# A change to a kernel

A Trainium2 kernel in raw Bass. Each change is traced through the code before it is run; then its result is given, and at the end why.

## The inputs

From the reference program:

~~~python
kernel_name = 'mk_adj_resnorm_d2_adj_r2_ad8b26'
_drawn_inputs = setup_inputs
def setup_inputs(seed: int=0):
    np.random.seed(seed)
    _w = jnp.asarray
    def _rec_inputs():
        import jax
        import jax.numpy as jnp
        _gk = jax.random.key(seed)
        x = -9.806e-05 + 1 * jax.random.normal(jax.random.fold_in(_gk, 1), (4096, 64), jnp.float32)
        _a = jax.random.bernoulli(jax.random.fold_in(_gk, 2), 0.000976562, (4096, 4096))
        _a = jnp.logical_or(_a, jnp.swapaxes(_a, -1, -2))
        _a = jnp.logical_or(_a, jnp.eye(4096, dtype=bool))
        adj = _a.astype(jnp.int32)
        return (x, adj)
    x, adj = _rec_inputs()
    def _L0_gnn_setup():
        import jax, jax.numpy as jnp
        import numpy as np
        ALPHA = 0.2
        NEG_BIG = -9000000000000000.0
        key = jax.random.key(seed)
        k1, k2, k3, k4, k5 = jax.random.split(key, 5)
        N, M, F_in, F_out = (4096, 4096, 64, 64)
        item_embs = jax.random.normal(k1, (N, F_in), dtype=jnp.float32)
        entity_embs = jax.random.normal(k2, (M, F_in), dtype=jnp.float32)
        adj = jax.random.randint(k3, (N, M), 0, 2, dtype=jnp.int32)
        W = jax.random.normal(k4, (F_in, F_out), dtype=jnp.float32)
        a = jax.random.normal(k5, (2 * F_out, 1), dtype=jnp.float32)
        return {'item_embs': item_embs, 'entity_embs': entity_embs, 'adj': adj, 'W': W, 'a': a}
    _L0_gnn_all = _L0_gnn_setup()
    _L0_gnn_in = {k: v for k, v in _L0_gnn_all.items() if k in ('entity_embs', 'W', 'a')}
    del _L0_gnn_all
    def _L1_gnn_setup():
        import jax, jax.numpy as jnp
        import numpy as np
        N = 6144
        IN_C = 64
        OUT_C = 64
        NEG_INF = -1000000000.0
        key = jax.random.key(seed)
        k1, k2, k3, k4 = jax.random.split(key, 4)
        x = jax.random.normal(k1, (N, IN_C), dtype=jnp.float32)
        edge_index = jax.random.randint(k2, (N, N), 0, 2, dtype=jnp.int32)
        weight_w = jax.random.normal(k3, (IN_C, OUT_C), dtype=jnp.float32) * (1.0 / np.sqrt(IN_C))
        weight_a = jax.random.normal(k4, (2 * OUT_C, 1), dtype=jnp.float32) * (1.0 / np.sqrt(OUT_C))
        bias = jnp.zeros((OUT_C,), dtype=jnp.float32)
        return {'x': x, 'edge_index': edge_index, 'weight_w': weight_w, 'weight_a': weight_a, 'bias': bias}
    _L1_gnn_all = _L1_gnn_setup()
    _L1_gnn_in = {k: v for k, v in _L1_gnn_all.items() if k in ('weight_w', 'weight_a', 'bias')}
    del _L1_gnn_all
    return {'x': x, 'adj': adj, 'L0_gnn_entity_embs': _L0_gnn_in['entity_embs'], 'L0_gnn_W': _L0_gnn_in['W'], 'L0_gnn_a': _L0_gnn_in['a'], 'L1_gnn_weight_w': _L1_gnn_in['weight_w'], 'L1_gnn_weight_a': _L1_gnn_in['weight_a'], 'L1_gnn_bias': _L1_gnn_in['bias']}
def setup_inputs(seed=0):
    import zlib
    import numpy as np
    out = dict(_drawn_inputs(seed))
    spreads = {'L1_gnn_bias': (0.0, 0.1)}
    factors = {}
    for name, (base, spread) in spreads.items():
        noise = np.random.default_rng([zlib.crc32(name.encode()), seed]).standard_normal(out[name].shape)
        drawn = base * np.exp(spread * noise) if base else spread * noise
        out[name] = jnp.asarray(drawn.astype(out[name].dtype))
    for name, factor in factors.items():
        out[name] = (out[name] * factor).astype(out[name].dtype)
    return out
~~~

## The kernel

This version passes the check below. Parts that the changes do not touch are left out, as marked.

~~~python
from contextlib import ExitStack
import concourse.bass as bass
from concourse import mybir
F32 = mybir.dt.float32
BF16 = mybir.dt.bfloat16
FP8 = mybir.dt.float8e4
I8 = mybir.dt.int8
I32 = mybir.dt.int32
ALU = mybir.AluOpType
ACT = mybir.ActivationFunctionType
AX = mybir.AxisListType
P = 128
ALPHAS = (0.2, 0.01)
LN_EPS = 1e-5
ONE_AS_INT8, HALF_AS_INT8 = 56.0, 48.0
MASK_MARGIN = 60.0
WIDTHS = ((4, 8, 8, 8, 4), (4, 8, 8, 8, 4))
SEEDS = ((22, 28, 28, 22, 4), (28, 18, 18, 10, 0))
def build(nc, x, adj, E, W0, a0, W1, a1, bias, out):
    N, F = x.shape
    F1 = F + 1
    G = 32
    JT = N // P
    chunks = [(l, sum(w[:c]), w[c]) for l, w in enumerate(WIDTHS) for c in range(len(w))]
    NCH = len(chunks)
    NC = len(WIDTHS[0])
    assert all(sum(w) == JT for w in WIDTHS)
    RT = max(max(w) for w in WIDTHS)
    CW = RT * P
    HALF = N // 2
    Q = 4
    QW = N // Q
    BY_ACT = WIDTHS[0][0] + WIDTHS[0][1]
    AHEAD = 2 * (WIDTHS[0][0] + 1)
    EARLY_J = 10
    SEED_AHEAD = 2
    LAG = 2
    SETUP_AT = 3
    GT = 4
    PB = 3
    ZB = 3
    BANK = 512
    FIRSTS = (0, NC)
    LASTS = (NC - 1, NCH - 1)
    u_scr = nc.dram_tensor("u_row_scratch", [N], BF16, kind="Internal").ap()
    s_scr = nc.dram_tensor("S_rows_scratch", [2, N], F32, kind="Internal").ap()
    with ExitStack() as ctx:
        def sb(name, shape, dt=F32):
            return ctx.enter_context(nc.sbuf_tensor(name, shape, dt))
        def sem(name):
            return ctx.enter_context(nc.semaphore(name))
        v = sb("v", [P, JT, N], FP8)
        v_bytes = v[:, :, :].bitcast(I8)
        adj_in = sb("adj_in", [P, 2, HALF], I32)
        u_row = sb("u_row", [P, N], BF16)
        S_row = sb("S_row", [P, 2, CW])
        Pm = sb("Pm", [P, PB, CW])
        VE = sb("VE", [P, JT, F])
        X = sb("X", [P, JT, F1])
        junk = sb("junk", [P, 2, 5 * N // 16], I8)
        D = sb("D", [P, 2, RT, P], BF16)
# ... lines 62 to 89 left out
        flag = sb("flag", [P, 2, RT])
# ... lines 91 to 94 left out
        ext = sb("ext", [P, 3])
        g3 = sb("g3", [P, 3])
        uoff = sb("uoff", [P, 2])
        tmin, halfR, Alo1, Alo2, Alo, K = (sb(n, [P, 1]) for n in ("tmin", "halfR", "Alo1", "Alo2", "Alo", "K"))
        tanh_bias = sb("tanh_bias", [P, 1])
        acol = sb("acol", [F, 4])
        prod = Pm[:, 0:2, :].rearrange("p a b -> p (a b)").rearrange("p (n f) -> p n f", f=F)
# ... lines 102 to 108 left out
        zps = ctx.enter_context(nc.psum_tensor("zps", [P, ZB, CW], F32))
        acc = ctx.enter_context(nc.psum_tensor("acc", [P, 2, BANK], F32))
        w_loaded, b_loaded, e_loaded, x_loaded = sem("w_loaded"), sem("b_loaded"), sem("e_loaded"), sem("x_loaded")
        adj_landed = [sem("adj_landed0"), sem("adj_landed1")]
        S_landed = [sem("S_landed0"), sem("S_landed1")]
        u_landed = [sem(f"u_landed{c}") for c in range(NC)]
        scr_written, out_written = sem("scr_written"), sem("out_written")
# ... lines 116 to 124 left out
        uS_ready, uS_turned, rows_saved = sem("uS_ready"), sem("uS_turned"), sem("rows_saved")
        colsum_done, tot_done, totrep_saved = sem("colsum_done"), sem("tot_done"), sem("totrep_saved")
        totW_done, totW_saved = sem("totW_done"), sem("totW_saved")
        tanh_done, compared, max_done, D_ready = sem("tanh_done"), sem("compared"), sem("max_done"), sem("D_ready")
        turned, z_done, exp_done, pv_done = sem("turned"), sem("z_done"), sem("exp_done"), sem("pv_done")
        seed_done = sem("seed_done")
        acc_saved, proj_done, o_saved = sem("acc_saved"), sem("proj_done"), sem("o_saved")
# ... lines 132 to 137 left out
        def layer(C):
            return chunks[C][0]
        def R(C):
            return chunks[C][2]
        def xcols(C):
            return slice(chunks[C][1], chunks[C][1] + chunks[C][2])
        def rows(C):
            return slice(chunks[C][1] * P, (chunks[C][1] + chunks[C][2]) * P)
        def written(event):
            return 32 * min(event, NC - 1) + 16 * (event == NC)
        def early(q):
            n = chunks[NC - 1][1]
            if q == Q - 1:
                return slice(n * P, N)
            return slice(q * n // (Q - 1) * P, (q + 1) * n // (Q - 1) * P)
        def u_of(q):
            return [c for c in range(NC) if early(q).start < rows(c).stop and rows(c).start < early(q).stop]
        users = []
        for C in range(NCH):
            for J in range(JT):
                if C in FIRSTS:
                    users += [("totals", layer(C))] * (J == 2) + [("totals W", layer(C))] * (J == 5)
                else:
                    users += [("sums", C - 1)] * (J == 4) + [("rows", C - 1)] * (J == 22 and layer(C) == 0)
                users += [("step", JT * C + J)]
            if C in LASTS:
                users += [("sums", C)]
# ... lines 165 to 167 left out
        def buf(what, number):
            return place[what, number] % ZB
        def wait_buf(eng, what, number):
            n = place[what, number]
            if n >= ZB:
                what, number = users[n - ZB]
                eng.wait_ge({"step": exp_done, "sums": o_saved, "rows": rows_saved, "totals": totrep_saved,
                             "totals W": totW_saved, "u": u_saved}[what],
                            {"rows": number + 2, "u": JT // GT + 1}.get(what, number + 1))
        seeded_steps = set()
        for C in range(NCH):
# ... lines 179 to 185 left out
        def seeded(k):
            return k in seeded_steps
        def seeds(k):
            return sum(seeded(i) for i in range(k))
        def wait_v(eng, H):
            if H < 2 * BY_ACT:
                eng.wait_ge(tanh_done, H + 1)
            else:
                eng.wait_ge(compared, H + 1 - 2 * BY_ACT)
        def wait_S(eng, C):
            if C < 2:
                eng.wait_ge(S_first_landed[C], 16)
            else:
                eng.wait_ge(S_landed[C % 2], 16 * (C // 2))
        def group_tiles(C):
            return 2 if R(C) > 4 else 1
        def pieces_before(C):
            return Q * sum(R(c) for c in range(C))
        def u_bank(g):
            z = g // 2 % 2 if g < JT // GT else buf("u", NC - 1)
            return zps[:, z, g % 2 * BANK:(g % 2 + 1) * BANK]
        def udiag(g):
            return D[:, g // 2 % 2, g % 2 * GT:(g % 2 + 1) * GT, :]
        def stored(C):
            return 16 * (C - NC + 1)
        def halves_at(C, J):
            if C + 1 >= NC:
                return []
            first, end = max(AHEAD, 2 * chunks[C + 1][1]), 2 * (chunks[C + 1][1] + R(C + 1))
            return [h for h in range(first, end) if (h - first) * 27 // (end - first) == J]
        def pieces_at(C, J):
            if C + 1 == NC:
                n = (Q - 2) * R(NC)
                return [(i, i % R(NC), i // R(NC)) for i in range(n) if EARLY_J + i * (JT - EARLY_J) // n == J]
            if C + 1 == NCH:
                return []
            n = Q * R(C + 1)
            return [(i, i // Q, i % Q) for i in range(n) if i * 29 // n + 1 == J]
        def chain(eng, sem_, count):
            def link(ins):
                count[0] += 1
                ins.then_inc(sem_, 1)
                eng.wait_ge(sem_, count[0])
            return link
        @block.sync
        def _(sp):
            def load_half(H):
                if H >= 2:
                    wait_v(sp, H - 2)
                sp.dma_start(adj_in[:, H % 2, :], adj[H // 2 * P:(H // 2 + 1) * P, H % 2 * HALF:(H % 2 + 1) * HALF])\
                    .then_inc(adj_landed[H % 2], 16)
            def load_S(C):
                if C >= 2:
                    sp.wait_ge(z_done, JT * (C - 1) - seeds(JT * (C - 1)))
                    sp.wait_ge(seed_done, seeds(JT * (C - 1)))
                sp.dma_start(S_row[:, C % 2, 0:R(C) * P], s_scr[layer(C):layer(C) + 1, rows(C)]
                             .broadcast_to([P, R(C) * P])).then_inc(S_landed[C % 2], 16)
            def store_rows(C):
                sp.wait_ge(rows_saved, C + 2)
                if C < NC - 1:
                    sp.dma_start(u_scr[rows(C)].rearrange("(n m) -> n m", m=P), rowsU[0:R(C), :])\
                        .then_inc(scr_written, 16)
                sp.dma_start(s_scr[1, rows(C)].rearrange("(n m) -> n m", m=P), rowsS[0:R(C), :])\
                    .then_inc(scr_written, 16)
# ... lines 250 to 252 left out
            def store_out(C):
                sp.wait_ge(new_done, C + 1)
                sp.dma_start(out[rows(C), :].rearrange("(r p) f -> p r f", p=P), tB[:, 0:R(C), :])\
                    .then_inc(out_written, 16)
            sp.dma_start(wraw[:, 0, :], W0).then_inc(w_loaded, 16)
            for k in range(2):
                sp.dma_start(acol[:, k:k + 1], a0[k * F:(k + 1) * F, :]).then_inc(w_loaded, 16)
            sp.dma_start(VE[:, :, :], E.rearrange("(n p) f -> p n f", p=P)).then_inc(e_loaded, 16)
            for H in range(AHEAD):
                load_half(H)
            for C in range(NCH):
                for J in range(JT):
                    for H in halves_at(C, J):
                        load_half(H)
                if C == NC - 1:
                    sp.wait_ge(max_done, pieces_before(NC))
                    sp.wait_ge(scr_written, written(NC - 2))
                    for c in range(NC - 2):
                        load_u(c)
# ... lines 272 to 275 left out
                    store_rows(NC - 1)
                    sp.wait_ge(scr_written, written(NC))
                    load_S(NC + 1)
                elif 1 <= C < NC:
                    store_rows(C - 1)
                    load_S(C + 1)
                elif NC < C < NCH - 1:
                    load_S(C + 1)
                if C > NC:
                    store_out(C - 1)
            store_out(NCH - 1)
            sp.wait_ge(out_written, stored(NCH - 1))
        def epilogue(eng, ns, link, C, sums=None, squares=None, inverse=None, scores=None):
            n = R(C)
            b3 = [P, n, F]
            xs = X[:, xcols(C), 0:F]
            h, tAf, tBf = o[:, 0:n, 0:F], tA[:, 0:n, 0:F], tB[:, 0:n, :]
            def per_row(t):
                return t.unsqueeze(2).broadcast_to(b3)
            def per_feature(t):
                return t.unsqueeze(1).broadcast_to(b3)
            eng.wait_ge(totW_saved, layer(C) + 1)
            eng.wait_ge(proj_done, C + 1)
            eng.wait_ge(D_ready, C + 1)
            link(ns.tensor_tensor(tA[:, 0:n, :], flag[:, C % 2, 0:n].unsqueeze(2).broadcast_to([P, n, F1]),
                                  totW[:, :].unsqueeze(1).broadcast_to([P, n, F1]), ALU.mult))
            eng.wait_ge(o_saved, C + 1)
            ns.tensor_tensor(o[:, 0:n, :], o[:, 0:n, :], tA[:, 0:n, :], ALU.add).then_inc(flag_added, 1)
            if C in LASTS:
                reciprocal(C)
            eng.wait_ge(rden_done, C + 1)
            link(ns.tensor_tensor(h, h, per_row(rden[:, 0:n]), ALU.mult))
            if C == 0:
                eng.wait_ge(x_loaded, 16)
            link(ns.tensor_tensor(tBf, h, xs, ALU.add))
            if layer(C) == 0:
                ns.tensor_scalar(tAf, tBf, 0.0, -3.0e38, ALU.min, ALU.max).then_inc(min_done, 1)
                eng.wait_ge(min_done, C + 1)
                link(ns.tensor_tensor(tBf, tBf, tAf, ALU.subtract))
                link(ns.tensor_tensor(tBf, tBf, xs, ALU.add))
                eng.wait_ge(elu_done, C + 1)
                link(ns.tensor_scalar(h, h, 1.0, -1.0, ALU.mult, ALU.add))
                ns.tensor_tensor(tBf, tBf, h, ALU.add).then_inc(y_done, 1)
            else:
                if C == NC:
                    eng.wait_ge(b_loaded, 16)
                ns.tensor_tensor(tBf, tBf, per_feature(bias_bc[:, :]), ALU.add).then_inc(y_done, 1)
            if C in LASTS:
                sums(C)
            eng.wait_ge(tot1_done, C + 1)
            link(ns.tensor_scalar(mean[:, 0:n], tot1[:, 0:n], -1.0 / F, 0.0, ALU.mult, ALU.add))
            link(ns.tensor_tensor(tBf, tBf, per_row(mean[:, 0:n]), ALU.add))
            ns.tensor_tensor(tAf, tBf, tBf, ALU.mult).then_inc(sq_done, 1)
            (squares if C in LASTS else inverse)(C)
            eng.wait_ge(rstd_done, C + 1)
            ns.tensor_tensor(xs if layer(C) == 0 else tBf, tBf, per_row(rstd[:, 0:n]), ALU.mult).then_inc(new_done, 1)
            if layer(C) == 0:
                eng.wait_ge(new_done, C + 1)
                ns.tensor_tensor(tAf, xs, per_feature(wbc[:, 2, :]), ALU.mult).then_inc(sprod_done, 1)
                ns.tensor_tensor(tBf, xs, per_feature(wbc[:, 3, :]), ALU.mult).then_inc(tprod_done, 1)
                if C in LASTS:
                    scores(C)
        def reciprocal(C):
            nc.vector.wait_ge(flag_added, C + 1)
            nc.vector.reciprocal(rden[:, 0:R(C)], o[:, 0:R(C), F]).then_inc(rden_done, 1)
        @block.gpsimd
        def _(pool):
            link = chain(pool, pool_chain, [0])
            g = nc.gpsimd
            g.memset(identf[:, :], 0.0).then_inc(ident_done, 1)
            g.memset(W1p[:, :], 0.0).then_inc(memsets, 1)
            g.memset(totW[:, F:F1], float(N)).then_inc(memsets, 1)
            g.memset(ones[:, :], 1.0).then_inc(memsets, 1)
            g.memset(onesb[:, :], 1.0).then_inc(memsets, 1)
            for tiles, byte, value in ((slice(0, BY_ACT), ONE_AS_INT8, 1.0), (slice(BY_ACT, JT), HALF_AS_INT8, 0.5)):
                g.memset(u_unit[:, tiles], 1.0 / byte).then_inc(memsets, 1)
                g.memset(g_unit[:, tiles], 1.0 / value).then_inc(memsets, 1)
            g.memset(mhalf[:, :], -0.5).then_inc(memsets, 1)
            g.memset(X[:, :, F:F1], 1.0).then_inc(memsets, 1)
            pool.wait_ge(ident_done, 1)
            g.affine_select(out=identf[:, :], in_=identf[:, :], compare_op=ALU.not_equal, fill=1.0,
                            base=0, pattern=[[-1, P]], channel_multiplier=1).then_inc(ident_done, 1)
            def inverse(C):
                pool.wait_ge(tot2_done, C + 1)
                link(g.tensor_scalar(var[:, 0:R(C)], tot2[:, 0:R(C)], 1.0 / F, LN_EPS, ALU.mult, ALU.add))
                g.tensor_tensor(rstd[:, 0:R(C)], var[:, 0:R(C)], mhalf[:, 0:R(C)], ALU.pow).then_inc(rstd_done, 1)
            def extremes(l):
                pool.wait_ge(ext_done, l + 1)
                g.partition_all_reduce(g3[:, :], ext[:, :], P, bass.bass_isa.ReduceOp.max).then_inc(g3_done, 1)
            pool.wait_ge(wbc_saved, 1)
            pool.wait_ge(x_loaded, 16)
            g.tensor_tensor(xprod, X[:, :, 0:F], wbc[:, 0, :].unsqueeze(1).broadcast_to([P, JT, F]), ALU.mult)\
                .then_inc(xprod_done, 1)
            extremes(0)
            pool.wait_ge(rows_saved, 1)
            pool.dma_start(s_scr[0, :].rearrange("(n m) -> n m", m=P), rowsS[:, :]).then_inc(S_first_written, 16)
            pool.wait_ge(S_first_written, 16)
            for C in range(2):
                pool.dma_start(S_row[:, C, 0:R(C) * P], s_scr[0:1, rows(C)].broadcast_to([P, R(C) * P]))\
                    .then_inc(S_first_landed[C], 16)
            pool.wait_ge(memsets, 5)
            pool.wait_ge(W1p_loaded, 48)
            for half in range(2):
                at, cols = slice(half * F, half * F + F - 1), slice(half * F1, half * F1 + F)
                link(g.tensor_tensor(W1p[at, cols], W1p[at, cols], W1_first[at, :], ALU.subtract))
            for half in range(2):
                g.tensor_copy(W1p[:, half * F1 + F:(half + 1) * F1], identf[:, (half + 1) * F - 1:(half + 1) * F])\
                    .then_inc(W1p_done, 1)
            for C in range(NCH):
                if C in LASTS:
                    inverse(C)
                else:
                    epilogue(pool, g, link, C, inverse=inverse)
                if C == NC - 1:
                    extremes(1)
        @block.scalar
        def _(act):
# ... lines 393 to 403 left out
            act.dma_start(bias_bc[:, :], bias.rearrange("(one f) -> one f", one=1).broadcast_to([P, F]))\
                .then_inc(b_loaded, 16)
            def convert(H):
                act.wait_ge(adj_landed[H % 2], 16 * (H // 2 + 1))
                a.activation(v[:, H // 2, H % 2 * HALF:(H % 2 + 1) * HALF], adj_in[:, H % 2, :], ACT.Tanh,
                             bias=tanh_bias[:, :], scale=40.0, saturate=False).then_inc(tanh_done, 1)
            def save_rows(C):
                act.wait_ge(uS_turned, C + 2)
                if C:
                    act.wait_ge(scr_written, written(C))
                else:
                    act.wait_ge(S_first_written, 16)
                if C < NC - 1:
                    a.activation(rowsU[0:R(C), :], zps[0:R(C), buf("rows", C), 0:P], ACT.Copy)
                a.activation(rowsS[0:R(C), :], zps[0:R(C), buf("rows", C), BANK:BANK + P], ACT.Copy)\
                    .then_inc(rows_saved, 1)
            def save_u(g, sl):
                act.wait_ge(uspread_done, g + 1)
                a.activation(u_row[:, sl], u_bank(g)[:, 0:sl.stop - sl.start], ACT.Copy).then_inc(u_saved, 1)
            def save_totals(l):
                act.wait_ge(tot_done, l + 1)
                a.activation(totrep, zps[0:F, buf("totals", l), 0:1].broadcast_to([F, P]), ACT.Copy)\
                    .then_inc(totrep_saved, 1)
            def save_totals_W(l):
                act.wait_ge(totW_done, l + 1)
                if l:
                    act.wait_ge(flag_added, NC)
                a.activation(totW[:, 0:F], zps[:, buf("totals W", l), 0:F], ACT.Copy)\
                    .then_inc(totW_saved, 1)
            def save_acc(C):
                act.wait_ge(pv_done, JT * (C + 1))
                if 1 <= C <= NC:
                    act.wait_ge(uS_ready, C + 1)
                if C > NC:
                    act.wait_ge(out_written, stored(C - 1))
                w, n = R(C) // 2 * P, group_tiles(C)
                sums = a.activation(acc_sums[:, 0:w], acc[:, 0, 0:w], ACT.Copy)
                if layer(C):
                    sums.then_inc(acc_saved, 1)
                    return
                groups = R(C) // n * G
                a.activation(acc_dens[0:groups, 0:n * P], acc[0:groups, 1, 0:n * P], ACT.Copy)\
                    .then_inc(acc_saved, 1)
            def save_o(C):
                act.wait_ge(proj_done, C + 1)
                if C:
                    act.wait_ge(new_done, C)
                h, n = R(C) // 2, group_tiles(C)
                groups = R(C) // n
                z = zps[:, buf("sums", C), :]
                if layer(C):
                    for s in range(2):
                        last = a.activation(o[:, s * h:(s + 1) * h, :], z[:, 0:h * 2 * P]
                                            .rearrange("p (r c) -> p r c", c=2 * P)[:, :, s * F1:(s + 1) * F1], ACT.Copy)
                    last.then_inc(o_saved, 1)
                    return
                for s in range(2):
                    a.activation(o[:, s * h:(s + 1) * h, 0:F], z[:, 0:h * P]
                                 .rearrange("p (r s f) -> p s r f", s=2, f=F)[:, s], ACT.Copy)
                a.activation(o[:, 0:R(C), F].rearrange("p (q r) -> p r q", r=n),
                             z[:, BANK:BANK + 4 * n].rearrange("p (r q) -> p r q", q=4)[:, :, 0:groups],
                             ACT.Copy).then_inc(o_saved, 1)
            def elu_exp(C):
                act.wait_ge(min_done, C + 1)
                a.activation(o[:, 0:R(C), 0:F], tA[:, 0:R(C), 0:F], ACT.Exp).then_inc(elu_done, 1)
            act.wait_ge(bias_set, 1)
            for H in range(SETUP_AT):
                convert(H)
            for g in range(JT // GT):
                save_u(g, slice(g * GT * P, (g + 1) * GT * P))
            for H in range(SETUP_AT, AHEAD):
                convert(H)
            for C in range(NCH):
                act.wait_ge(ebias_done, 3 * (layer(C) + 1))
                wait_S(act, C)
                for J in range(JT):
                    k = JT * C + J
                    if C not in FIRSTS:
                        if J == 2:
                            save_acc(C - 1)
                        if J == 5:
                            save_o(C - 1)
                        if J == 10 and layer(C) == 0:
                            elu_exp(C - 1)
                        if J == 23 and layer(C) == 0:
                            save_rows(C - 1)
                    elif J == 3:
                        save_totals(layer(C))
                    elif J == 6:
                        save_totals_W(layer(C))
                    for H in halves_at(C, J):
                        if H < 2 * BY_ACT:
                            convert(H)
                    for n in seeds_at.get(k, []):
                        wait_buf(act, "step", n)
                        a.activation(zps[:, buf("step", n), 0:R(C) * P], S_row[:, C % 2, 0:R(C) * P], ACT.Relu,
# ... lines 500 to 518 left out
        def _(dve):
# ... lines 520 to 542 left out
            def scalars(l):
# ... lines 544 to 553 left out
                link(d.tensor_scalar(tmin[:, :], g3[:, 1:2], -1.0, None, ALU.mult))
                if l == 0:
                    link(d.tensor_scalar(uoff[:, 0:1], g3[:, 1:2], 1.0, None, ALU.add))
                link(d.tensor_tensor(halfR[:, :], g3[:, 0:1], g3[:, 1:2], ALU.add))
                link(d.tensor_scalar(halfR[:, :], halfR[:, :], 0.5, MASK_MARGIN, ALU.mult, ALU.add))
                link(d.tensor_scalar(Alo1[:, :], g3[:, 2:3], -(1.0 - al), None, ALU.mult))
                link(d.scalar_tensor_tensor(Alo2[:, :], g3[:, 0:1], -al, Alo1[:, :], ALU.mult, ALU.add))
                link(d.scalar_tensor_tensor(Alo[:, :], g3[:, 0:1], -1.0, Alo2[:, :], ALU.mult, ALU.min))
                link(d.tensor_tensor(K[:, :], Alo[:, :], halfR[:, :], ALU.subtract))
                if l:
                    dve.wait_ge(exp_done, JT * NC)
                d.tensor_scalar(ntau_col[:, :], t_col[:, :], al - 1.0, None, ALU.mult).then_inc(ebias_done, 1)
                d.tensor_scalar(ebias[:, 0, :], t_col[:, :], al, K[:, 0:1], ALU.mult, ALU.add).then_inc(ebias_done, 1)
                d.tensor_scalar(ebias[:, 1, :], t_col[:, :], K[:, 0:1], None, ALU.add).then_inc(ebias_done, 1)
            def column_totals(l):
                V = (VE, X)[l]
                d.tensor_reduce(colsum, V[:, :, 0:F].rearrange("p n f -> p f n"), AX.X, ALU.add).then_inc(colsum_done, 1)
            def compare(H):
                dve.wait_ge(adj_landed[H % 2], 16 * (H // 2 + 1))
                d.tensor_scalar(v[:, H // 2, H % 2 * HALF:(H % 2 + 1) * HALF], adj_in[:, H % 2, :], 0.0, 0.5,
                                ALU.is_gt, ALU.subtract, saturate=False).then_inc(compared, 1)
            def row_max(C, n, r, q):
                at = pieces_before(C) + n
                rt = chunks[C][1] + r
                cols = slice(q * QW, (q + 1) * QW)
                if layer(C) == 0:
                    wait_v(dve, 2 * rt + q // 2)
                if C == 0:
                    dve.wait_ge(u_saved, (q + 1) * QW // (GT * P))
                if C == NC:
                    cols = early(q)
                    for c in u_of(q):
                        if c < NC - 1:
                            dve.wait_ge(u_landed[c], 16)
                        else:
                            dve.wait_ge(u_saved, JT // GT + 1)
                if at >= 2:
                    dve.wait_ge(max_done, at - 1)
                d.tensor_tensor_reduce(out=junk[:, at % 2, 0:cols.stop - cols.start],
                                       in0=v_bytes[:, rt, cols], in1=u_row[:, cols], scale=1.0, scalar=-3.0e38,
                                       op0=ALU.mult, op1=ALU.max, accum_out=um[:, r, q:q + 1]).then_inc(max_done, 1)
            def diagonals(C):
# ... lines 596 to 606 left out
                if C >= 2:
                    dve.wait_ge(flag_added, C - 1)
                    dve.wait_ge(turned, JT * (C - 1))
                link(d.tensor_scalar(flag[:, C % 2, 0:n], um8_, 0.0, 1.0, ALU.is_lt, ALU.mult))
                for r in range(n):
                    last = d.tensor_scalar(D[:, C % 2, r, :], identb[:, :], g8[:, r:r + 1], None, ALU.mult)
                last.then_inc(D_ready, 1)
            def spread_u(g, u, n):
                if g >= GT:
# ... lines 616 to 618 left out
            def sums(C):
                dve.wait_ge(y_done, C + 1)
                d.tensor_reduce(tot1[:, 0:R(C)], tB[:, 0:R(C), :], AX.X, ALU.add).then_inc(tot1_done, 1)
            def squares(C):
                dve.wait_ge(sq_done, C + 1)
                d.tensor_reduce(tot2[:, 0:R(C)], tA[:, 0:R(C), 0:F], AX.X, ALU.add).then_inc(tot2_done, 1)
            def scores(C):
                xc = xcols(C)
                dve.wait_ge(sprod_done, C + 1)
                link(d.tensor_reduce(s_col[:, xc], tA[:, 0:R(C), 0:F], AX.X, ALU.add))
                dve.wait_ge(tprod_done, C + 1)
                link(d.tensor_reduce(t_col[:, xc], tB[:, 0:R(C), :], AX.X, ALU.add))
                dve.wait_ge(uS_turned, C + 1)
                d.tensor_scalar(uS[:, 0, 0:R(C)], t_col[:, xc], uoff[:, 1:2], None, ALU.add)
                d.tensor_scalar(uS[:, 1, 0:R(C)], s_col[:, xc], -(1.0 - ALPHAS[1]), None, ALU.mult)\
                    .then_inc(uS_ready, 1)
# ... lines 635 to 647 left out
            for C in range(NCH):
                wait_S(dve, C)
                nxt = C + 1
                for J in range(JT):
                    k = JT * C + J
                    if C not in FIRSTS:
                        if J == 7:
                            reciprocal(C - 1)
                        if J == 13:
                            sums(C - 1)
                        if J == 17:
                            squares(C - 1)
                        if J == 21 and layer(C) == 0:
                            scores(C - 1)
                    if not seeded(k):
                        dve.wait_ge(turned, k + 1)
                        z = zps[:, buf("step", k), 0:R(C) * P]
                        d.scalar_tensor_tensor(z, S_row[:, C % 2, 0:R(C) * P], tau_col[:, J:J + 1], z,
                                               ALU.max, ALU.add).then_inc(z_done, 1)
                    if J == 1 and C in FIRSTS:
                        column_totals(layer(C))
                    for H in halves_at(C, J):
                        if H >= 2 * BY_ACT:
                            compare(H)
                    for n, r, q in pieces_at(C, J):
                        row_max(nxt, n, r, q)
                    if J == JT - 2 and nxt < NCH and nxt != NC:
# ... lines 675 to 688 left out
        def _(pe):
# ... lines 690 to 701 left out
            def turn_rows(C):
                pe.wait_ge(uS_ready, C + 2)
                wait_buf(pe, "rows", C)
                z, n = buf("rows", C), R(C)
                if C < NC - 1:
                    t.transpose(zps[0:n, z, 0:P], uS[:, 0, 0:n], identf[:, :])
                t.transpose(zps[0:n, z, BANK:BANK + P], uS[:, 1, 0:n], identf[:, :]).then_inc(uS_turned, 1)
# ... lines 709 to 716 left out
            def totals(l):
                pe.wait_ge(colsum_done, l + 1)
                wait_buf(pe, "totals", l)
                t.matmul(zps[0:F, buf("totals", l), 0:1], colsum, ones[:, 0:1], start=True, stop=True)\
                    .then_inc(tot_done, 1)
# ... lines 722 to 726 left out
            def project(C):
                pe.wait_ge(acc_saved, C + 1)
                wait_buf(pe, "sums", C)
                z = buf("sums", C)
                if layer(C):
                    pe.wait_ge(W1p_done, 2)
                    for r in range(R(C) // 2):
                        last = t.matmul(zps[:, z, r * 2 * P:r * 2 * P + 2 * F1], acc_sums[:, r * P:(r + 1) * P],
                                        W1p[:, :], start=True, stop=True)
                    last.then_inc(proj_done, 1)
                    return
                for r in range(R(C) // 2):
                    t.matmul(zps[:, z, r * P:(r + 1) * P], acc_sums[:, r * P:(r + 1) * P],
                             identf[:, :], start=True, stop=True)
                n, groups = group_tiles(C), R(C) // group_tiles(C)
                for r in range(n):
                    last = t.matmul(zps[:, z, BANK + r * 4:BANK + r * 4 + groups],
                                    acc_dens[0:groups * G, r * P:(r + 1) * P], pick[0:groups * G, 0:groups],
                                    start=True, stop=True)
                last.then_inc(proj_done, 1)
            def product(k):
                C, J = k // JT, k % JT
# ... lines 749 to 754 left out
                V, w = (VE[:, J, :], X[:, J, 1:F1])[layer(C)], R(C) // 2 * P
                first, end = J == 0, J == JT - 1
                for s in range(2):
                    last = t.matmul(acc[s * F:(s + 1) * F, 0, 0:w], V, Pm[:, k % PB, s * w:(s + 1) * w],
                                    start=first, stop=end)
                if layer(C):
                    last.then_inc(pv_done, 1)
                    return
                w = group_tiles(C) * P
# ... lines 764 to 777 left out
            for C in range(NCH):
                pe.wait_ge(D_ready, C + 1)
                for J in range(JT):
                    k = JT * C + J
                    if C not in FIRSTS:
                        if J == 4:
                            project(C - 1)
                        if J == 22 and layer(C) == 0:
                            turn_rows(C - 1)
                    elif J == 2:
                        totals(layer(C))
# ... lines 789 to 809 left out
_INS = ["x", "adj", "L0_gnn_entity_embs", "L0_gnn_W", "L0_gnn_a", "L1_gnn_weight_w", "L1_gnn_weight_a", "L1_gnn_bias"]
def kernel(**inputs):
    import numpy as _np
    import concourse.bacc as _bacc
    from concourse.bass_utils import run_bass_kernel_spmd as _run
    nc = _bacc.Bacc("TRN2", target_bir_lowering=False, num_devices=1)
    arrays, args = {}, []
    for name in _INS:
        a = _np.ascontiguousarray(inputs[name])
        arrays[f"in_{name}"] = a
        args.append(nc.dram_tensor(f"in_{name}", a.shape, mybir.dt.from_np(a.dtype), kind="ExternalInput").ap())
    out = nc.dram_tensor("out", inputs["x"].shape, F32, kind="ExternalOutput").ap()
# ... lines 822 to 825 left out
~~~

## The check

Each version is built for the chip and then run in the instruction-level simulator with its race detector on. The run must end, and the outputs must be finite and agree with the reference within bounds. A version can fail by a data race, a semaphore race, a deadlock, NaN or inf, wrong values, a read of memory that it has not written, or a refusal by the build. The simulator fills memory that was never written with NaN and refuses most reads of bytes that still belong to an earlier tile. The race detector takes semaphore waits and drains, with what follows from them, as order. Queue order serves between TensorE's matmuls and transposes, except in the row-tile case below; on another engine it does not order a compute instruction's write after an earlier compute instruction's read, whatever the distance. It also counts as data races, when nothing orders them, two engines on one PSUM bank and 32-partition quadrant, reads included; two matmuls from different row tiles of one tiling mode into one bank and quadrant; and two Pool instructions in which different Q7 cores both read or both write the same 16 partitions, the cores being counted from each operand's start partition. A wait on an engine's compute instruction covers its earlier compute instructions. Most reads of SBUF or PSUM bytes last written under another tensor's name are refused, padding included.

## Change 1, to the kernel above

~~~diff
--- before.py
+++ after.py
@@ -1,4 +1,5 @@
 from contextlib import ExitStack
+from itertools import islice
 import concourse.bass as bass
 from concourse import mybir
 F32 = mybir.dt.float32
@@ -12,10 +13,11 @@
 P = 128
 ALPHAS = (0.2, 0.01)
 LN_EPS = 1e-5
-ONE_AS_INT8, HALF_AS_INT8 = 56.0, 48.0
-MASK_MARGIN = 60.0
+ONE_AS_INT8 = 56.0
+FP8_OF_BYTE_1 = 2.0 ** -9
+MASK_MARGIN = 120.0
 WIDTHS = ((4, 8, 8, 8, 4), (4, 8, 8, 8, 4))
-SEEDS = ((22, 28, 28, 22, 4), (28, 18, 18, 10, 0))
+SEEDS = ((29, 20, 20, 12, 4), (28, 20, 21, 10, 0))
 def build(nc, x, adj, E, W0, a0, W1, a1, bias, out):
     N, F = x.shape
     F1 = F + 1
@@ -30,15 +32,17 @@
     HALF = N // 2
     Q = 4
     QW = N // Q
-    BY_ACT = WIDTHS[0][0] + WIDTHS[0][1]
-    AHEAD = 2 * (WIDTHS[0][0] + 1)
+    BY_ACT = WIDTHS[0][0]
+    PRE = (0, 10, 8, 4)
     EARLY_J = 10
+    SOON, LATE = (7, 10, 13, 17, 21, 22, 23), (12, 14, 18, 23, 27, 28, 29)
     SEED_AHEAD = 2
     LAG = 2
     SETUP_AT = 3
     GT = 4
     PB = 3
     ZB = 3
+    AB = 3
     BANK = 512
     FIRSTS = (0, NC)
     LASTS = (NC - 1, NCH - 1)
@@ -51,7 +55,7 @@
             return ctx.enter_context(nc.semaphore(name))
         v = sb("v", [P, JT, N], FP8)
         v_bytes = v[:, :, :].bitcast(I8)
-        adj_in = sb("adj_in", [P, 2, HALF], I32)
+        adj_in = sb("adj_in", [P, AB, HALF], I32)
         u_row = sb("u_row", [P, N], BF16)
         S_row = sb("S_row", [P, 2, CW])
         Pm = sb("Pm", [P, PB, CW])
@@ -95,7 +99,7 @@
         ext = sb("ext", [P, 3])
         g3 = sb("g3", [P, 3])
         uoff = sb("uoff", [P, 2])
-        tmin, halfR, Alo1, Alo2, Alo, K = (sb(n, [P, 1]) for n in ("tmin", "halfR", "Alo1", "Alo2", "Alo", "K"))
+        tmin, fullR, Alo1, Alo2, Alo, K = (sb(n, [P, 1]) for n in ("tmin", "fullR", "Alo1", "Alo2", "Alo", "K"))
         tanh_bias = sb("tanh_bias", [P, 1])
         acol = sb("acol", [F, 4])
         prod = Pm[:, 0:2, :].rearrange("p a b -> p (a b)").rearrange("p (n f) -> p n f", f=F)
@@ -109,7 +113,7 @@
         zps = ctx.enter_context(nc.psum_tensor("zps", [P, ZB, CW], F32))
         acc = ctx.enter_context(nc.psum_tensor("acc", [P, 2, BANK], F32))
         w_loaded, b_loaded, e_loaded, x_loaded = sem("w_loaded"), sem("b_loaded"), sem("e_loaded"), sem("x_loaded")
-        adj_landed = [sem("adj_landed0"), sem("adj_landed1")]
+        adj_landed = [sem(f"adj_landed{b}") for b in range(AB)]
         S_landed = [sem("S_landed0"), sem("S_landed1")]
         u_landed = [sem(f"u_landed{c}") for c in range(NC)]
         scr_written, out_written = sem("scr_written"), sem("out_written")
@@ -125,7 +129,7 @@
         uS_ready, uS_turned, rows_saved = sem("uS_ready"), sem("uS_turned"), sem("rows_saved")
         colsum_done, tot_done, totrep_saved = sem("colsum_done"), sem("tot_done"), sem("totrep_saved")
         totW_done, totW_saved = sem("totW_done"), sem("totW_saved")
-        tanh_done, compared, max_done, D_ready = sem("tanh_done"), sem("compared"), sem("max_done"), sem("D_ready")
+        tanh_done, clamped, max_done, D_ready = sem("tanh_done"), sem("clamped"), sem("max_done"), sem("D_ready")
         turned, z_done, exp_done, pv_done = sem("turned"), sem("z_done"), sem("exp_done"), sem("pv_done")
         seed_done = sem("seed_done")
         acc_saved, proj_done, o_saved = sem("acc_saved"), sem("proj_done"), sem("o_saved")
@@ -152,13 +156,15 @@
             return slice(q * n // (Q - 1) * P, (q + 1) * n // (Q - 1) * P)
         def u_of(q):
             return [c for c in range(NC) if early(q).start < rows(c).stop and rows(c).start < early(q).stop]
+        def epilogue_at(C):
+            return LATE if 1 <= C < NC - 1 else SOON
         users = []
         for C in range(NCH):
             for J in range(JT):
                 if C in FIRSTS:
                     users += [("totals", layer(C))] * (J == 2) + [("totals W", layer(C))] * (J == 5)
                 else:
-                    users += [("sums", C - 1)] * (J == 4) + [("rows", C - 1)] * (J == 22 and layer(C) == 0)
+                    users += [("sums", C - 1)] * (J == 4) + [("rows", C - 1)] * (J == epilogue_at(C)[5] and layer(C) == 0)
                 users += [("step", JT * C + J)]
             if C in LASTS:
                 users += [("sums", C)]
@@ -191,7 +197,7 @@
             if H < 2 * BY_ACT:
                 eng.wait_ge(tanh_done, H + 1)
             else:
-                eng.wait_ge(compared, H + 1 - 2 * BY_ACT)
+                eng.wait_ge(clamped, H + 1 - 2 * BY_ACT)
         def wait_S(eng, C):
             if C < 2:
                 eng.wait_ge(S_first_landed[C], 16)
@@ -208,11 +214,8 @@
             return D[:, g // 2 % 2, g % 2 * GT:(g % 2 + 1) * GT, :]
         def stored(C):
             return 16 * (C - NC + 1)
-        def halves_at(C, J):
-            if C + 1 >= NC:
-                return []
-            first, end = max(AHEAD, 2 * chunks[C + 1][1]), 2 * (chunks[C + 1][1] + R(C + 1))
-            return [h for h in range(first, end) if (h - first) * 27 // (end - first) == J]
+        def halves_of(C):
+            return range(2 * chunks[C][1], 2 * (chunks[C][1] + R(C)))
         def pieces_at(C, J):
             if C + 1 == NC:
                 n = (Q - 2) * R(NC)
@@ -230,10 +233,10 @@
         @block.sync
         def _(sp):
             def load_half(H):
-                if H >= 2:
-                    wait_v(sp, H - 2)
-                sp.dma_start(adj_in[:, H % 2, :], adj[H // 2 * P:(H // 2 + 1) * P, H % 2 * HALF:(H % 2 + 1) * HALF])\
-                    .then_inc(adj_landed[H % 2], 16)
+                if H >= AB:
+                    wait_v(sp, H - AB)
+                sp.dma_start(adj_in[:, H % AB, :], adj[H // 2 * P:(H // 2 + 1) * P, H % 2 * HALF:(H % 2 + 1) * HALF])\
+                    .then_inc(adj_landed[H % AB], 16)
             def load_S(C):
                 if C >= 2:
                     sp.wait_ge(z_done, JT * (C - 1) - seeds(JT * (C - 1)))
@@ -258,11 +261,12 @@
             for k in range(2):
                 sp.dma_start(acol[:, k:k + 1], a0[k * F:(k + 1) * F, :]).then_inc(w_loaded, 16)
             sp.dma_start(VE[:, :, :], E.rearrange("(n p) f -> p n f", p=P)).then_inc(e_loaded, 16)
-            for H in range(AHEAD):
+            for H in range(2 * (WIDTHS[0][0] + WIDTHS[0][1])):
                 load_half(H)
             for C in range(NCH):
-                for J in range(JT):
-                    for H in halves_at(C, J):
+                if 1 <= C < NC - 1:
+                    load_S(C + 1)
+                    for H in halves_of(C + 1):
                         load_half(H)
                 if C == NC - 1:
                     sp.wait_ge(max_done, pieces_before(NC))
@@ -278,14 +282,13 @@
                     load_S(NC + 1)
                 elif 1 <= C < NC:
                     store_rows(C - 1)
-                    load_S(C + 1)
                 elif NC < C < NCH - 1:
                     load_S(C + 1)
                 if C > NC:
                     store_out(C - 1)
             store_out(NCH - 1)
             sp.wait_ge(out_written, stored(NCH - 1))
-        def epilogue(eng, ns, link, C, sums=None, squares=None, inverse=None, scores=None):
+        def epilogue(eng, ns, link, C, sums=None, squares=None, inverse=None, scores=None, between=None):
             n = R(C)
             b3 = [P, n, F]
             xs = X[:, xcols(C), 0:F]
@@ -303,6 +306,8 @@
             ns.tensor_tensor(o[:, 0:n, :], o[:, 0:n, :], tA[:, 0:n, :], ALU.add).then_inc(flag_added, 1)
             if C in LASTS:
                 reciprocal(C)
+            if between:
+                between()
             eng.wait_ge(rden_done, C + 1)
             link(ns.tensor_tensor(h, h, per_row(rden[:, 0:n]), ALU.mult))
             if C == 0:
@@ -310,6 +315,8 @@
             link(ns.tensor_tensor(tBf, h, xs, ALU.add))
             if layer(C) == 0:
                 ns.tensor_scalar(tAf, tBf, 0.0, -3.0e38, ALU.min, ALU.max).then_inc(min_done, 1)
+                if between:
+                    between()
                 eng.wait_ge(min_done, C + 1)
                 link(ns.tensor_tensor(tBf, tBf, tAf, ALU.subtract))
                 link(ns.tensor_tensor(tBf, tBf, xs, ALU.add))
@@ -322,10 +329,14 @@
                 ns.tensor_tensor(tBf, tBf, per_feature(bias_bc[:, :]), ALU.add).then_inc(y_done, 1)
             if C in LASTS:
                 sums(C)
+            if between:
+                between()
             eng.wait_ge(tot1_done, C + 1)
             link(ns.tensor_scalar(mean[:, 0:n], tot1[:, 0:n], -1.0 / F, 0.0, ALU.mult, ALU.add))
             link(ns.tensor_tensor(tBf, tBf, per_row(mean[:, 0:n]), ALU.add))
             ns.tensor_tensor(tAf, tBf, tBf, ALU.mult).then_inc(sq_done, 1)
+            if between:
+                between()
             (squares if C in LASTS else inverse)(C)
             eng.wait_ge(rstd_done, C + 1)
             ns.tensor_tensor(xs if layer(C) == 0 else tBf, tBf, per_row(rstd[:, 0:n]), ALU.mult).then_inc(new_done, 1)
@@ -347,7 +358,7 @@
             g.memset(totW[:, F:F1], float(N)).then_inc(memsets, 1)
             g.memset(ones[:, :], 1.0).then_inc(memsets, 1)
             g.memset(onesb[:, :], 1.0).then_inc(memsets, 1)
-            for tiles, byte, value in ((slice(0, BY_ACT), ONE_AS_INT8, 1.0), (slice(BY_ACT, JT), HALF_AS_INT8, 0.5)):
+            for tiles, byte, value in ((slice(0, BY_ACT), ONE_AS_INT8, 1.0), (slice(BY_ACT, JT), 1.0, FP8_OF_BYTE_1)):
                 g.memset(u_unit[:, tiles], 1.0 / byte).then_inc(memsets, 1)
                 g.memset(g_unit[:, tiles], 1.0 / value).then_inc(memsets, 1)
             g.memset(mhalf[:, :], -0.5).then_inc(memsets, 1)
@@ -381,9 +392,22 @@
             for half in range(2):
                 g.tensor_copy(W1p[:, half * F1 + F:(half + 1) * F1], identf[:, (half + 1) * F - 1:(half + 1) * F])\
                     .then_inc(W1p_done, 1)
+            def clamp(H):
+                pool.wait_ge(adj_landed[H % AB], 16 * (H // AB + 1))
+                g.tensor_scalar(v_bytes[:, H // 2, H % 2 * HALF:(H % 2 + 1) * HALF], adj_in[:, H % AB, :], 1.0, 0.0,
+                                ALU.min, ALU.max).then_inc(clamped, 1)
+            for H in halves_of(1):
+                clamp(H)
             for C in range(NCH):
                 if C in LASTS:
                     inverse(C)
+                elif C + 2 < NC:
+                    todo = iter(halves_of(C + 2))
+                    for H in islice(todo, PRE[C + 1]):
+                        clamp(H)
+                    epilogue(pool, g, link, C, inverse=inverse, between=lambda: clamp(next(todo)))
+                    for H in todo:
+                        clamp(H)
                 else:
                     epilogue(pool, g, link, C, inverse=inverse)
                 if C == NC - 1:
@@ -404,8 +428,8 @@
             act.dma_start(bias_bc[:, :], bias.rearrange("(one f) -> one f", one=1).broadcast_to([P, F]))\
                 .then_inc(b_loaded, 16)
             def convert(H):
-                act.wait_ge(adj_landed[H % 2], 16 * (H // 2 + 1))
-                a.activation(v[:, H // 2, H % 2 * HALF:(H % 2 + 1) * HALF], adj_in[:, H % 2, :], ACT.Tanh,
+                act.wait_ge(adj_landed[H % AB], 16 * (H // AB + 1))
+                a.activation(v[:, H // 2, H % 2 * HALF:(H % 2 + 1) * HALF], adj_in[:, H % AB, :], ACT.Tanh,
                              bias=tanh_bias[:, :], scale=40.0, saturate=False).then_inc(tanh_done, 1)
             def save_rows(C):
                 act.wait_ge(uS_turned, C + 2)
@@ -471,7 +495,7 @@
                 convert(H)
             for g in range(JT // GT):
                 save_u(g, slice(g * GT * P, (g + 1) * GT * P))
-            for H in range(SETUP_AT, AHEAD):
+            for H in range(SETUP_AT, 2 * BY_ACT):
                 convert(H)
             for C in range(NCH):
                 act.wait_ge(ebias_done, 3 * (layer(C) + 1))
@@ -483,17 +507,14 @@
                             save_acc(C - 1)
                         if J == 5:
                             save_o(C - 1)
-                        if J == 10 and layer(C) == 0:
+                        if J == epilogue_at(C)[1] and layer(C) == 0:
                             elu_exp(C - 1)
-                        if J == 23 and layer(C) == 0:
+                        if J == epilogue_at(C)[6] and layer(C) == 0:
                             save_rows(C - 1)
                     elif J == 3:
                         save_totals(layer(C))
                     elif J == 6:
                         save_totals_W(layer(C))
-                    for H in halves_at(C, J):
-                        if H < 2 * BY_ACT:
-                            convert(H)
                     for n in seeds_at.get(k, []):
                         wait_buf(act, "step", n)
                         a.activation(zps[:, buf("step", n), 0:R(C) * P], S_row[:, C % 2, 0:R(C) * P], ACT.Relu,
@@ -554,12 +575,12 @@
                 link(d.tensor_scalar(tmin[:, :], g3[:, 1:2], -1.0, None, ALU.mult))
                 if l == 0:
                     link(d.tensor_scalar(uoff[:, 0:1], g3[:, 1:2], 1.0, None, ALU.add))
-                link(d.tensor_tensor(halfR[:, :], g3[:, 0:1], g3[:, 1:2], ALU.add))
-                link(d.tensor_scalar(halfR[:, :], halfR[:, :], 0.5, MASK_MARGIN, ALU.mult, ALU.add))
+                link(d.tensor_tensor(fullR[:, :], g3[:, 0:1], g3[:, 1:2], ALU.add))
+                link(d.tensor_scalar(fullR[:, :], fullR[:, :], MASK_MARGIN, None, ALU.add))
                 link(d.tensor_scalar(Alo1[:, :], g3[:, 2:3], -(1.0 - al), None, ALU.mult))
                 link(d.scalar_tensor_tensor(Alo2[:, :], g3[:, 0:1], -al, Alo1[:, :], ALU.mult, ALU.add))
                 link(d.scalar_tensor_tensor(Alo[:, :], g3[:, 0:1], -1.0, Alo2[:, :], ALU.mult, ALU.min))
-                link(d.tensor_tensor(K[:, :], Alo[:, :], halfR[:, :], ALU.subtract))
+                link(d.tensor_tensor(K[:, :], Alo[:, :], fullR[:, :], ALU.subtract))
                 if l:
                     dve.wait_ge(exp_done, JT * NC)
                 d.tensor_scalar(ntau_col[:, :], t_col[:, :], al - 1.0, None, ALU.mult).then_inc(ebias_done, 1)
@@ -568,10 +589,6 @@
             def column_totals(l):
                 V = (VE, X)[l]
                 d.tensor_reduce(colsum, V[:, :, 0:F].rearrange("p n f -> p f n"), AX.X, ALU.add).then_inc(colsum_done, 1)
-            def compare(H):
-                dve.wait_ge(adj_landed[H % 2], 16 * (H // 2 + 1))
-                d.tensor_scalar(v[:, H // 2, H % 2 * HALF:(H % 2 + 1) * HALF], adj_in[:, H % 2, :], 0.0, 0.5,
-                                ALU.is_gt, ALU.subtract, saturate=False).then_inc(compared, 1)
             def row_max(C, n, r, q):
                 at = pieces_before(C) + n
                 rt = chunks[C][1] + r
@@ -607,7 +624,7 @@
                 if C >= 2:
                     dve.wait_ge(flag_added, C - 1)
                     dve.wait_ge(turned, JT * (C - 1))
-                link(d.tensor_scalar(flag[:, C % 2, 0:n], um8_, 0.0, 1.0, ALU.is_lt, ALU.mult))
+                link(d.tensor_scalar(flag[:, C % 2, 0:n], um8_, 0.5, 1.0, ALU.is_lt, ALU.mult))
                 for r in range(n):
                     last = d.tensor_scalar(D[:, C % 2, r, :], identb[:, :], g8[:, r:r + 1], None, ALU.mult)
                 last.then_inc(D_ready, 1)
@@ -651,13 +668,13 @@
                 for J in range(JT):
                     k = JT * C + J
                     if C not in FIRSTS:
-                        if J == 7:
+                        if J == epilogue_at(C)[0]:
                             reciprocal(C - 1)
-                        if J == 13:
+                        if J == epilogue_at(C)[2]:
                             sums(C - 1)
-                        if J == 17:
+                        if J == epilogue_at(C)[3]:
                             squares(C - 1)
-                        if J == 21 and layer(C) == 0:
+                        if J == epilogue_at(C)[4] and layer(C) == 0:
                             scores(C - 1)
                     if not seeded(k):
                         dve.wait_ge(turned, k + 1)
@@ -666,9 +683,6 @@
                                                ALU.max, ALU.add).then_inc(z_done, 1)
                     if J == 1 and C in FIRSTS:
                         column_totals(layer(C))
-                    for H in halves_at(C, J):
-                        if H >= 2 * BY_ACT:
-                            compare(H)
                     for n, r, q in pieces_at(C, J):
                         row_max(nxt, n, r, q)
                     if J == JT - 2 and nxt < NCH and nxt != NC:
@@ -755,8 +769,9 @@
                 V, w = (VE[:, J, :], X[:, J, 1:F1])[layer(C)], R(C) // 2 * P
                 first, end = J == 0, J == JT - 1
                 for s in range(2):
-                    last = t.matmul(acc[s * F:(s + 1) * F, 0, 0:w], V, Pm[:, k % PB, s * w:(s + 1) * w],
-                                    start=first, stop=end)
+                    for f in range(0, F, G):
+                        last = t.matmul(acc[s * F + f:s * F + f + G, 0, 0:w], V[:, f:f + G],
+                                        Pm[:, k % PB, s * w:(s + 1) * w], start=first, stop=end)
                 if layer(C):
                     last.then_inc(pv_done, 1)
                     return
@@ -782,7 +797,7 @@
                     if C not in FIRSTS:
                         if J == 4:
                             project(C - 1)
-                        if J == 22 and layer(C) == 0:
+                        if J == epilogue_at(C)[5] and layer(C) == 0:
                             turn_rows(C - 1)
                     elif J == 2:
                         totals(layer(C))
@@ -812,7 +827,7 @@
     import numpy as _np
     import concourse.bacc as _bacc
     from concourse.bass_utils import run_bass_kernel_spmd as _run
-    nc = _bacc.Bacc("TRN2", target_bir_lowering=False, num_devices=1)
+    nc = _bacc.Bacc("TRN2", target_bir_lowering=False, num_devices=1, dynamic_dma_scratch_size=4096)
     arrays, args = {}, []
     for name in _INS:
         a = _np.ascontiguousarray(inputs[name])
~~~

### Trace

1. Hunks in order.
- Constants: `ONE_AS_INT8` stays, `FP8_OF_BYTE_1 = 2.0 ** -9` is new, `MASK_MARGIN` goes to 120, and `SEEDS` changes.
- `BY_ACT` becomes 4. `PRE`, `SOON`, `LATE` and `AB = 3` are new, and `AHEAD` goes.
- `adj_in` becomes [P, 3, 2048] I32. `adj_landed` becomes three semaphores.
- `halfR` becomes `fullR`, and `compared` becomes `clamped`.
- `epilogue_at(C)` places the epilogue parts and the "rows" users. `halves_of` replaces `halves_at`.
- SP: 24 halves are loaded up front. For C = 1..3, `load_S(C + 1)` and the next chunk's halves come before `store_rows`.
- `epilogue` gets four `between()` calls.
- Pool: the unit memsets change, and `clamp(H)` writes `v_bytes`.
- ACT: `convert` uses three slots and covers H 0..7 only.
- DVE: `compare` goes, the flag threshold becomes 0.5, and reciprocal, sums, squares and scores move to `epilogue_at`.
- PE: the product is split into 32-column matmuls, and `turn_rows` moves.
- DMA scratch is 4096.

2. Space. `adj_in` grows from 16384 to 24576 bytes per partition, +8192. The scratch falls from 16 KiB to 4096 bytes if the argument means that size, −12288. The net is more room. `zps` (12288) and `acc` (4096) still fill the 16 KiB of PSUM, unchanged.

3. Slots of `adj_in`. Load H waits for the consumer of H−3. H=8 waits `tanh_done` 6, H=10 waits 8, and H=11 waits `clamped` 1. The consumer waits `16 * (H // AB + 1)` on `adj_landed[H % AB]`. For H=11 that is 64 on slot 2, after H = 2, 5, 8, 11. One load is in flight per semaphore, so there is no shared count and no overwrite.

4. Values. `clamp` writes byte 0 or 1, and byte 1 read as float8e4 is 2^-9, matching `g_unit = 1/value`. The visible offset is the maximum of −t plus 1, so an edge should give at least about 1 and a non-edge 0. `um8_ < 0.5` separates them. The lines that form `g8` in `diagonals` are left out. They are unchanged, so they would fail if they named `halfR`; the change to `K` fits a one-sided mask. The operands are Pool, SBUF to SBUF, which is legal, and all start at partition 0.

5. SP's chunk 4. Is S(5) still loaded, now that the elif branch has lost `load_S`? Four lines before `store_rows(NC - 1)` are left out. `C == NC - 1` is tested first, and if the elif belongs to that test, C=4 never reached it. This cannot be settled from the print and carries no weight.

6. PE split. Outputs go to `acc` partitions 0, 32, 64, 96, each with 32 weight columns and its own quadrant. Each group starts at J=0 and ends at J=31 in its own quadrant, so no `first_mm` clears another open group's bits. `V[:, f:f + G]` is a slice of [P, 64]. `pv_done` sits on a later matmul, and matmuls complete in program order.

7. Pool's clamp schedule. Chunks start at tiles 0, 4, 12, 20, 28, so `halves_of` gives 8..23, 24..39, 40..55, 56..63 for chunks 1..4. Before the chunk loop Pool clamps 8..23. `epilogue` calls `between` after `flag_added`, `min_done`, `y_done` and `sq_done`, four times.
- C=0: `PRE[1]` = 10 gives 24..33 first, 34..37 between, 38..39 after.
- C=1: `PRE[2]` = 8 gives 40..47 first, 48..51 between, 52..55 after.
- C=2: `PRE[3]` = 4 gives 56..59 first, 60..63 between, none after.
`next(todo)` never runs dry.

8. DVE chunk 1, which needs halves 24..39. Can a piece wait on a clamp that waits on a later DVE instruction? Piece i comes at J = i*29//32+1 and needs half 24 + i//2. Half 34 (i=20) comes at J=19, after reciprocal (12). Half 37 (i=26) comes at J=24, after sums (18). Half 38 (i=28) has 812//32 = 25, so J=26, after squares (23). Every clamp can be reached: `epilogue(0)` needs only `tot2_done` 1 from `squares(0)` at J=23 before it ends. Chunk 1 runs through.

9. DVE chunk 2, which needs halves 40..55 for `nxt` = 3. Here R(3)=8, n=32, and the half is 40 + i//2.
- i=16 needs 48 at J=15. The first between needs only `flag_added`.
- i=20 needs 50 at J=19. It follows `y_done`, which needs reciprocal (J=12) and ACT's `elu_exp` at 14.
- i=22 needs 51 at J = 638//32+1 = 20. It follows `sq_done`, which needs `tot1_done` 2 from sums at J=18.
- i=24 has 696//32 = 21, so J=22. r=6 and q=0 give rt=26 and `wait_v(dve, 52)`, which is `dve.wait_ge(clamped, 52 + 1 - 8)` = 45.

10. Who raises `clamped` to 45? Halves 8..51 give 44 increments. The 45th is half 52, in `for H in todo: clamp(H)` after `epilogue(pool, g, link, 1, ...)`. That epilogue first calls `inverse(1)`, whose `pool.wait_ge(tot2_done, 2)` stands before `rstd_done`. `tot2_done` is raised only by `squares`. `squares(0)` gave 1 in chunk 1, and `squares(1)` is issued by DVE in chunk 2 at `J == epilogue_at(C)[3]`. `epilogue_at(2)` is `LATE`, since 1 <= 2 < 4, so that is J=23. `row_max` for i=24 is issued at J=22, ahead of it on the same in-order stream.

11. Is there a way round the cycle? ACT converts only H < 8, so no other engine raises `clamped`. In `epilogue`, `squares` is called only for C in LASTS (4 and 9), and its body is a DVE instruction anyway. The wait in `row_max` applies because `layer(3) == 0`. The old placement had squares at J=17 and its own DVE `compare` before the pieces, so the passing version had no such edge. DVE waits for Pool's clamp of 52 and Pool waits for DVE's squares(1). No DMA timing enters, so the cycle holds on every schedule.

12. Chunk 3 for comparison: halves 56..63 are all clamped by the fourth between, before `inverse(2)`. That placement has no such dependency, so only chunk 2 closes the loop.

13. Weighing. Slots, values, PE quadrants and space show no fault in the printed lines, and S(5) stays unseen. The cycle at chunk 2, J=22, is fixed by `PRE[2] = 8`, four `between` calls and `LATE[3] = 23`. It is met before any output is stored. The forecast is a deadlock: DVE at `clamped >= 45`, Pool at `tot2_done >= 2`, and the others then starve behind them.

Verdict before the run: it deadlocks (chance of passing: 4 in 100).

### Result

The version deadlocked.

~~~text
DeadlockException: Deadlock detected!
simulate(): machine quiescent with 52 timeline(s) still parked — deadlock:
  core 0 I-1111: parked on SemWait { wait: SyncWait { sync_type: semaphore, id: 151, ant_name: Some("z_done"), wait_mode: sem_ge_imm, wait_value: Some(26), wait_reg: None }, receive_overhead_ns: 4 }
  core 0 I-173: parked on SemWait { wait: SyncWait { sync_type: semaphore, id: 147, ant_name: Some("clamped"), wait_mode: sem_ge_imm, wait_value: Some(45), wait_reg: None }, receive_overhead_ns: 0 }
  core 0 I-2662: parked on SemWait { wait: SyncWait { sync_type: semaphore, id: 147, ant_name: Some("clamped"), wait_mode: sem_ge_imm, wait_value: Some(45), wait_reg: None }, receive_overhead_ns: 11 }
  core 0 I-428: parked on SemWait { wait: SyncWait { sync_type: semaphore, id: 165, ant_name: Some("tot2_done"), wait_mode: sem_ge_imm, wait_value: Some(2), wait_reg: None }, receive_overhead_ns: 35 }
[cut]
~~~

## Trying a fix

Steps 9 and 10 found it: `clamped` 45 parks DVE's `row_max` and, by `wait_v(sp, 52)`, SP's half 55; `tot2_done` 2 is Pool's `inverse(1)`. The message is cut. Half 52 must precede `inverse(1)`; raising `PRE[2]` to 10 supplies that and keeps `LATE`.

~~~diff
--- before.py
+++ after.py
@@ -34,5 +34,5 @@
     QW = N // Q
     BY_ACT = WIDTHS[0][0]
-    PRE = (0, 10, 8, 4)
+    PRE = (0, 10, 10, 4)
     EARLY_J = 10
     SOON, LATE = (7, 10, 13, 17, 21, 22, 23), (12, 14, 18, 23, 27, 28, 29)
~~~

Pool now clamps 40..49 first, 50..53 between, and 54..55 last. Half 52 follows `y_done`, half 53 `sq_done`; DVE needs them at J=22 and J=24, after sums at J=18. Halves 54 and 55 come at J=26 and J=28, after squares at J=23. `todo` still yields four. Counts and space stay. Chunks 3 to 9 have never run, so left-out lines or the changed mask may hide a second fault; a pass is more likely. Chance of passing: 84 in 100.

The patched version passed the check.

The run confirms that the cycle is gone and that chunks 3 to 9 end with right values; the patched version was not run on a chip. It cures the fault and gives up no part of the change. The try's "must precede `inverse(1)`" is too strong: with 22 for 23 in `LATE`, `squares(1)` would stand ahead of piece 24 at J=22, which also breaks the cycle; no run tested that.

## Why change 1 failed

The rule comes from the code: each in-order engine stops at its wait, and the only increment sits behind the other's stopped wait. Before the change DVE made those halves itself with `compare`, ahead of the pieces, so no piece waited on Pool. A chip would hang too (not run); the Trainium skill's page on debugging hangs names unsatisfiable semaphore waits as a cause.

The trace in hindsight. Step 10 decided it, with 44 increments against a wait for 45.

Two side remarks are false as worded.
- Step 8, "needs only `tot2_done` 1": `epilogue` for chunk 0 also waits on `rden_done`, `elu_done` and `tot1_done`, among others. `tot2_done` is merely the last DVE gate before half 38's clamp.
- Step 9, "needs only `flag_added`": nothing waits on it before the first `between()`. The epilogue's waits on other engines there are `totW_saved`, `proj_done`, `D_ready` and `o_saved`.

Neither changes the verdict.

Step 5 (S(5)) and step 4 (`g8`) rested on left-out lines. The patched version leaves both alone and passes, which settles them for the simulator.

To carry over. When work moves to an in-order engine that also waits on the work's consumer, directly or through other engines, count the items finished before each of those waits. Compare the first item behind the wait with the step at which the consumer needs it and the step at which the consumer releases the wait.
